# A change to a kernel

A Trainium2 kernel in raw Bass. Each change is traced through the code before it is run; then its result is given, and at the end why.

## The inputs

From the reference program:

~~~python
kernel_name = 'mk_xattn_ffn_d2_seqx_r4_218cd8'
~~~

The reference program's inputs, by name, type and shape:

~~~text
x: float32 [4, 1024, 256]
ctx_1024: float32 [4, 77, 256]
mask_SxS2_bk1: bool [1024, 77]
L0_xattn_W_q: float32 [256, 256]
L0_xattn_b_q: float32 [256]
L0_xattn_W_k: float32 [256, 256]
L0_xattn_b_k: float32 [256]
L0_xattn_W_v: float32 [256, 256]
L0_xattn_b_v: float32 [256]
L0_xattn_W_o: float32 [256, 256]
L0_xattn_b_o: float32 [256]
L0_ffn_Wg: float32 [256, 32]
L0_ffn_W1: float32 [32, 256, 128]
L0_ffn_W2: float32 [32, 128, 256]
L0_ffn_W3: float32 [32, 256, 128]
L0_ffn_Ws1: float32 [256, 256]
L0_ffn_Ws2: float32 [256, 256]
L0_ffn_Ws3: float32 [256, 256]
L1_xattn_Wq: float32 [256, 256]
L1_xattn_bq: float32 [256]
L1_xattn_Wk: float32 [256, 256]
L1_xattn_bk: float32 [256]
L1_xattn_Wv: float32 [256, 256]
L1_xattn_bv: float32 [256]
L1_xattn_We: float32 [256, 256]
L1_xattn_be: float32 [256]
L1_ffn_k0: bool [512, 1024]
L1_ffn_k1: bool [1024, 1024]
L1_ffn_k2: bool [1024, 256]
L1_ffn_s0: float32 []
L1_ffn_s1: float32 []
L1_ffn_s2: float32 []
~~~

## The kernel

This version passes the check below. Parts that the changes do not touch are left out, as marked.

~~~python
import math
from contextlib import ExitStack
import concourse.bass as bass
from concourse import mybir
F32, F32R = mybir.dt.float32, mybir.dt.float32r
BF16, F16 = mybir.dt.bfloat16, mybir.dt.float16
I32, U32, U8 = mybir.dt.int32, mybir.dt.uint32, mybir.dt.uint8
ALU = mybir.AluOpType
ACT = mybir.ActivationFunctionType
X_AXIS = mybir.AxisListType.X
ds = bass.ds
P = 128
BATCH, SEQ, D = 4, 1024, 256
KC = D // P
TOKENS = BATCH * SEQ
TILES = TOKENS // P
MT = 4
MACROS = TILES // MT
MW = MT * P
# ... lines 20 to 23 left out
GROUP = P // GROUPS
# ... lines 25 to 32 left out
EXPERTS, TOPK, HID = 32, 4, 128
CAP = 4 * TOKENS * TOPK // EXPERTS
ETILES = TOKENS * TOPK // P + EXPERTS
AHEAD = 8
REGION = CAP + P
SLOTS = EXPERTS * REGION
ROW = D + 3 * TOPK
# ... lines 40 to 42 left out
GATED_EARLY, SCATTERED_EARLY, TURNED_EARLY = 6, 4, 7
CUT = 10
# ... lines 45 to 47 left out
HALF = AHEAD // 2
LOADS = 8
PAIRS = TILES // 2
PW = 2 * P
FIRST = 3
# ... lines 53 to 58 left out
SECOND_LOAD = 84
# ... lines 60 to 62 left out
FEAT = 1024
FC = FEAT // P
# ... lines 65 to 67 left out
def every(eng, n, body, width=2):
# ... lines 69 to 79 left out
class Steps:
    def __init__(self, eng, sem, per=0):
        self.eng, self.sem, self.per, self.base, self.n = eng, sem, per, 0, 0
# ... lines 83 to 85 left out
    def done(self, ins):
        self.n += 1
        ins.then_inc(self.sem, 1)
        self.eng.wait_ge(self.sem, self.base + self.n)
def build(nc, a, out):
# ... lines 91 to 93 left out
    def sem(name):
        n_sem[0] += 1
        in_use.append(nc.alloc_semaphore(f"{name}_{n_sem[0]}"))
        return in_use[-1]
# ... lines 98 to 110 left out
    x_rows = nc.dram_tensor("x_rows", (SLOTS + P, ROW), F32, kind="Internal").ap()
    y_rows = nc.dram_tensor("y_rows", (TOKENS * TOPK, D), F32, kind="Internal").ap()
    X = always("X", [P, TILES, D])
    ident = always("ident", [P, P])
# ... lines 115 to 117 left out
    before = always("before", [P, P], BF16)
# ... lines 119 to 138 left out
    b0_flat, b1_flat, b2_flat = (b[:].rearrange("p c n -> p (c n)").bitcast(F32) for b in (B0, B1, B2))
    class Norm:
        def __init__(self, st, sem=sem):
# ... lines 142 to 145 left out
            self.summed, self.var_ready, self.var_eps, self.rstd_ready, self.held = (
                sem(n) for n in ("stats_summed", "var_ready", "var_eps", "rstd_ready", "held"))
# ... lines 148 to 168 left out
    def turn(pe, XN, psX):
        for c in range(KC):
            for t in range(MT):
                last = pe.transpose(psX[:, c, t * P:(t + 1) * P], XN[:, t, c * P:(c + 1) * P], ident[:])
# ... lines 173 to 177 left out
    def columns(sp, dst, row, loaded):
        turned = row.rearrange("(r o w) -> r w o", r=GROUPS, o=KC)
        with nc.allow_non_contiguous_dma(reason="one value of a bias to each partition"):
            for r in range(GROUPS):
                sp.dma_start(dst[r * GROUP:(r + 1) * GROUP, :], turned[r]).then_inc(loaded, 16)
# ... lines 183 to 193 left out
    class KeysValues:
        def __init__(self, st, carve, w, psK, psE):
# ... lines 196 to 209 left out
            self.k_in, self.v_in, self.bv_in, self.rows_in, self.k_ready, self.k_done, self.k_out, self.v_done, self.v_out = (
                sem(s) for s in ("k_in", "v_in", "bv_in", "bk_in", "k_ready", "k_done", "k_out", "v_done", "v_out"))
            self.v_stored, self.v_back, self.vs_blank, self.placed, self.v1_out, self.finished = (
                sem(s) for s in ("v_stored", "v_back", "vs_blank", "v_placed", "v1_out", "v_finished"))
            self.v_topped, self.v_turned, self.v_paired, self.v_spread, self.v_scaled, self.own_s = (
                sem(s) for s in ("v_topped", "v_turned", "v_paired", "v_spread", "v_scaled", "kv_own"))
# ... lines 216 to 267 left out
        def blanks(self, eng):
            eng.memset(self.VS[:, :, :, HD:VW], 1.0).then_inc(self.vs_blank, 1)
            eng.memset(KB[:, :, :, :, KEYS:KEYW], 0.0)
        def place_keys(self, eng):
            for o in range(KC):
                eng.wait_ge(self.k_out, o + 1)
                for b in range(BATCH):
                    eng.tensor_tensor(
                        KB[:, b, o, :, 0:KEYS], self.KT[:, o, b].unsqueeze(1).to_broadcast([P, 2, KEYS]),
                        side_of_row[:].unsqueeze(2).to_broadcast([P, 2, KEYS]), ALU.mult)
        def place_values(self, eng):
            eng.wait_ge(self.v_back, 16 * BATCH)
            for c in range(PCH):
                last = eng.tensor_tensor(
                    self.VC[:, :, 3 * c:3 * c + 3], self.VR[:, :, c].unsqueeze(2).to_broadcast([P, BATCH, 3, VW]),
                    head_of_pair[:, c, HEAD0[c]:HEAD0[c] + 3].unsqueeze(1).unsqueeze(3).to_broadcast(
                        [P, BATCH, 3, VW]), ALU.mult)
            last.then_inc(self.placed, 1)
# ... lines 286 to 292 left out
        def turn_top(self, pe):
            pe.wait_ge(self.v_topped, 1)
            pe.transpose(self.psE[0:1, 0:KEYS], self.v_top[:], ident[0:KEYS, 0:KEYS]).then_inc(self.v_turned, 1)
# ... lines 296 to 327 left out
    class Queries:
        def __init__(self, st, w):
# ... lines 330 to 336 left out
            self.psX = [banks(st, "psX", [P, KC, MW]) for _ in range(2)]
            self.psQ = banks(st, "psQ", [P, KC, MW])
            self.q_in, self.bias_in, self.wq_ready = (sem(s) for s in ("q_in", "bias_in", "wq_ready"))
            self.shift_ready, self.xn_ready, self.turned, self.x_out, self.q_done, self.q_out = (
                sem(s) for s in ("shift_ready", "xn_ready", "turned", "x_out", "q_done", "q_out"))
# ... lines 342 to 369 left out
        def high(self, act, m):
# ... lines 371 to 373 left out
            act.activation(self.XT[m % 2][:], self.psX[m % 2][:], ACT.Copy).then_inc(self.x_out, 1)
# ... lines 375 to 381 left out
        def turn_in(self, pe, m):
# ... lines 383 to 385 left out
            turn(pe, self.XN[m % 2], self.psX[m % 2]).then_inc(self.turned, 1)
# ... lines 387 to 397 left out
    def front(w):
# ... lines 399 to 406 left out
        kv = KeysValues(st, lambda n, s: space(st, n, s)[:], w, [psK[:, 0], psK[:, 1]], psK[:, 0])
        ctx_in, mask_in, cleared, consts, ident_ready, zeroed, ctx_turned, ctx_out, side_ready = (sem(s) for s in (
            "ctx_in", "mask_in", "cleared", "consts", "ident_ready", "zeroed", "ctx_turned", "ctx_out", "side_ready"))
        x_in = [sem("x_in") for _ in range(MACROS)]
        x_flat = a["x"].rearrange("b s d -> (b s) d")
        with nc.Block() as block:
            @block.sync
            def _(sp):
# ... lines 415 to 419 left out
                kv.load(sp)
                q.load(sp)
                for m in range(1, MACROS):
# ... lines 423 to 427 left out
                kv.store(sp)
                sp.dma_start(x_rows[SLOTS:SLOTS + P, :], zero_row[:, 0:ROW]).then_inc(cleared, 16)
                sp.wait_ge(cleared, 32)
                kv.fetch(sp)
            @block.gpsimd
            def _(pool):
                ready = Steps(pool, consts)
                ready.done(pool.memset(ones[:], 1.0))
                pool.affine_select(out=ident[:], in_=ones[:], compare_op=ALU.is_equal, fill=0.0, base=0,
# ... lines 437 to 458 left out
                q.power(pool, 0)
                kv.blanks(pool)
                q.power(pool, 1)
                q.power(pool, 2)
                pool.wait_ge(side_ready, 1)
# ... lines 464 to 471 stand in the diff
                dve.tensor_reduce(side_of_row[:], head_of_row[:].rearrange("p (r j) -> p j r", j=2), X_AXIS,
                                  ALU.add).then_inc(side_ready, 1)
                def stats(m):
                    dve.wait_ge(x_in[m], 16)
                    q.stats(dve, m)
                stats(0)
                stats(1)
                for m in range(MACROS):
                    if m + 2 < MACROS:
                        stats(m + 2)
                    if m == 0:
# ... lines 483 to 486 left out
                        dve.tensor_scalar(minus_ident[:], ident[:], -1.0, None, ALU.mult)
                    if m == 0:
                        kv.values_out(dve)
                        kv.top(dve)
                    if m == 2:
                        kv.power(dve)
                    if m == 3:
                        kv.scale(dve)
# ... lines 495 to 497 left out
                    if m == 6:
                        kv.low(dve)
            @block.scalar
            def _(act):
# ... lines 502 to 506 left out
                kv.permute(act)
                q.apply(act, 0)
                kv.keys_out(act)
                q.high(act, 0)
                q.weights_high(act)
                q.apply(act, 1)
                for m in range(MACROS):
                    if m + 1 < MACROS:
                        q.high(act, m + 1)
# ... lines 516 to 522 stand in the diff
                pe.wait_ge(ident_ready, 1)
                pe.wait_ge(ctx_in, 16)
                for c in range(KC):
                    for b in range(BATCH):
                        last = pe.transpose(q.psQ[:, c, b * P:b * P + KEYS], ctx[:, b, c * P:(c + 1) * P],
                                            ident[0:KEYS, 0:KEYS])
                    last.then_inc(ctx_turned, 1)
                pe.wait_ge(ctx_out, KC)
                kv.keys(pe)
                q.turn_in(pe, 0)
                kv.values(pe)
                for m in range(MACROS):
                    if m + 1 < MACROS:
                        q.turn_in(pe, m + 1)
                    if m == 2:
                        kv.turn_top(pe)
                    if m == 3:
                        kv.spread(pe)
# ... lines 541 to 547 left out
    def fetch_first(sp, fetched):
        for p in range(FIRST):
            sp.dma_start(first_rows(p), outputs_of(p)).then_inc(fetched[p], 16)
    class Feed:
        def __init__(self, st, w, fetched):
# ... lines 553 to 561 left out
            self.fetched = fetched + [sem("fetched") for _ in range(GBUFS)]
            self.q_in, self.bias_in, self.wq_ready = (sem(s) for s in ("q_in", "bias_in", "wq_ready"))
            self.halved, self.paired, self.summed, self.sum_own = (sem(s) for s in ("halved", "paired", "summed", "sum_own"))
            self.stats_out, self.var_ready, self.var_eps, self.rstd_ready, self.shift_ready = (
                sem(s) for s in ("stats_out", "var_ready", "var_eps", "rstd_ready", "shift_ready"))
            self.xn_ready, self.turned, self.x_out, self.q_done, self.q_out = (
                sem(s) for s in ("xn_ready", "turned", "x_out", "q_done", "q_out"))
        def due(self, t, k, first):
            p, rest = divmod(t - k, 2)
            return [p] if rest == 0 and first <= p < PAIRS else []
        def rows(self, p):
            return first_rows(p) if p < FIRST else self.G[(p - FIRST) % GBUFS][:]
        def landed(self, eng, p):
            if p < FIRST:
                eng.wait_ge(self.fetched[p], 16)
            else:
                eng.wait_ge(self.fetched[FIRST + (p - FIRST) % GBUFS], 16 * ((p - FIRST) // GBUFS + 1))
# ... lines 579 to 581 left out
        def fetch(self, sp):
            for p in range(FIRST, PAIRS):
                if p - GBUFS >= FIRST:
                    sp.wait_ge(self.summed, p - GBUFS + 1)
                sp.dma_start(self.rows(p), outputs_of(p)).then_inc(self.fetched[FIRST + (p - FIRST) % GBUFS], 16)
        def halve(self, pool, p):
            self.landed(pool, p)
            g, n = self.rows(p), p - FRONT + 1
# ... lines 590 to 605 left out
        def add(self, dve, p):
            x, g = X[:, 2 * p:2 * p + 2, :], self.rows(p)
            if self.by_vector(p):
                self.landed(dve, p)
# ... lines 610 to 654 left out
        def turn(self, pe, p, dst):
            pe.wait_ge(self.xn_ready, p + 1)
            for c in range(KC):
                for i in range(2):
                    last = pe.transpose(dst[:, c, i * P:(i + 1) * P], self.XN[p % 2][:, i, c * P:(c + 1) * P], ident[:])
# ... lines 660 to 669 left out
    def attend(w, masked, clear_outputs, load_ahead, tail=None, gate=None, fetched=None):
        st = ExitStack()
        feed = Feed(st, w, fetched) if fetched else None
# ... lines 673 to 685 left out
        loaded, padded, scored, max_ready, shifted, expd, turned, hi_out, lo_out = (sem(s) for s in (
            "loaded", "padded", "scored", "max_ready", "shifted", "expd", "turned", "hi_out", "lo_out"))
        pv_done, rden_ready, normed, c_turned, c_out, y_done, added, biased, y_cleared, wo_scaled = (sem(s) for s in (
# ... lines 689 to 737 left out
        with nc.Block() as block:
            @block.sync
            def _(sp):
# ... lines 741 to 746 left out
                sp.dma_start(wo[:], w["wo"].rearrange("(c p) n -> p c n", p=P)).then_inc(loaded, 16)
                sp.dma_start(bo[:], w["bo"].rearrange("(o n) -> o n", o=1).to_broadcast([P, D])).then_inc(loaded, 16)
# ... lines 749 to 760 left out
            def _(pool):
# ... lines 762 to 768 left out
                if feed:
                    for p in range(PAIRS + 1):
                        if p < PAIRS:
                            feed.power(pool, p)
                        if p == 1:
                            pool.wait_ge(loaded, 32)
# ... lines 775 to 780 left out
                else:
                    pool.wait_ge(loaded, 32)
# ... lines 783 to 805 left out
            def _(dve):
# ... lines 807 to 879 left out
                dve.wait_ge(loaded, 32)
# ... lines 881 to 946 left out
            def _(pe):
                def scores(t, u):
# ... lines 949 to 958 left out
                    for c in range(KC):
                        for r in range(GROUPS):
                            rows = slice(r * GROUP, (r + 1) * GROUP)
                            last = pe.matmul(psS[:, r, c * 2 * KEYW:(c + 1) * 2 * KEYW], QT[rows, c, t * P:(t + 1) * P],
                                             KB[rows, b, c].rearrange("p j k -> p (j k)"), start=c == 0 and not masked,
# ... lines 964 to 973 left out
                def turn_probs(t, u, g):
# ... lines 975 to 978 left out
                    for c in range(lo, hi):
                        last = pe.transpose(piece(t, g)[:, c - lo], flat[:, c * P:(c + 1) * P], ident[:])
# ... lines 981 to 994 left out
                def turn_context(t, u):
# ... lines 996 to 998 left out
                    for c in range(KC):
                        last = pe.transpose(psM[:, c * P:(c + 1) * P],
                                            CX[u][:].rearrange("p h v -> p (h v)")[:, c * P:(c + 1) * P], ident[:])
# ... lines 1002 to 1066 left out
        st.close()
    class Gate:
        def __init__(self, st):
            def keep(n):
                return nc.alloc_semaphore(f"gate_{n}")
# ... lines 1072 to 1077 stand in the diff
            self.wg = in_b2("wg", [P, KC, EXPERTS])
            self.dl, self.el = (in_b2(n, [P, MT, EXPERTS]) for n in ("dl", "el"))
            self.mx, self.sm, self.rs = (in_b2(n, [P, MT]) for n in ("mx", "sm", "rs"))
            self.top = in_b2("top", [P, MT, 8])
            self.idx = in_b2("idx", [P, MT, 8], U32)
# ... lines 1083 to 1108 left out
        def all_rows(self, sp):
            sp.wait_ge(self.tails_st, 16 * EXPERTS)
            for b in range(ROWBUFS):
                sp.wait_ge(self.scattered[b], SCATTERS * len(range(b, MACROS, ROWBUFS)))
        def recycled(self, eng, m):
            if m >= ROWBUFS:
                eng.wait_ge(self.scattered[m % ROWBUFS], SCATTERS * (m // ROWBUFS))
# ... lines 1116 to 1131 left out
        def scatter(self, pool, m, lo, hi, in_step):
# ... lines 1133 to 1135 left out
            for i in range(lo, hi):
                in_step(i)
                pool.indirect_dma_start(
                    x_rows[:, :], bass.IndirectOffsetOnAxis(ap=self.slot_s[m % ROWBUFS][:, i:i + 1], axis=0),
                    self.rows[m % ROWBUFS][:, i // TOPK, :], None, bounds_check=SLOTS - 1, oob_is_err=False,
                ).then_inc(self.scattered[m % ROWBUFS], 16)
        def apply(self, act, m, h):
            u = m % 2
            act.wait_ge(self.off_ready, m + 1)
            if h == 0:
                self.recycled(act, m)
                act.activation(self.rows[m % ROWBUFS][:, :, D + TOPK:D + 2 * TOPK], pair_id[:, m * MT:(m + 1) * MT, :], ACT.Copy)
            for i in (2 * h, 2 * h + 1):
                last = act.activation(self.rows[m % ROWBUFS][:, i:i + 1, 0:D], X[:, m * MT + i:m * MT + i + 1, :], ACT.Identity,
# ... lines 1150 to 1158 left out
        def tops(self, act, m):
            act.wait_ge(self.topped, m + 1)
            for t in range(MT):
                last = act.activation(self.rows[m % ROWBUFS][:, t, D + 2 * TOPK:], self.top[:, t, 0:TOPK], ACT.Identity,
                                      scale=self.rs[:, t:t + 1])
            last.then_inc(self.top_out, 1)
        def turn(self, pe, m, h, dst):
            pe.wait_ge(self.xn_ready, 2 * m + h + 1)
            for c in range(KC):
                for i in range(2):
                    last = pe.transpose(dst[:, c, i * P:(i + 1) * P],
                                        self.rows[m % ROWBUFS][:, 2 * h + i, c * P:(c + 1) * P], ident[:])
# ... lines 1171 to 1215 left out
        def index(self, dve, m):
# ... lines 1217 to 1221 left out
            self.own.done(dve.tensor_scalar(self.rows[m % ROWBUFS][:, :, D:D + TOPK], self.idx[:, :, 0:TOPK], 1.0, None, ALU.add))
        def mark(self, dve, m):
            self.own.done(dve.tensor_tensor(
                self.hot, self.rows[m % ROWBUFS][:, :, D:D + TOPK].unsqueeze(3).to_broadcast([P, MT, TOPK, EXPERTS]),
# ... lines 1226 to 1228 left out
        def place(self, dve, m):
# ... lines 1230 to 1236 left out
            self.own.done(dve.scalar_tensor_tensor(out=self.pos, in0=self.pen, scalar=float(4 * SLOTS), in1=self.pos,
# ... lines 1238 to 1244 left out
    class Tail:
        def __init__(self, norm, XN, name):
            self.norm, self.XN = norm, XN
            self.xn_ready, self.turned = sem(f"{name}_xn_ready"), sem(f"{name}_turned")
        def join(self, added, psS):
            self.added, self.psX = added, psS[:, 0:KC, :]
# ... lines 1251 to 1262 left out
        def turn_first(self, pe):
            pe.wait_ge(self.xn_ready, 1)
            turn(pe, self.XN, self.psX).then_inc(self.turned, 1)
    class LastTail(Tail):
        def __init__(self, norm, XN, XH, XL):
            super().__init__(norm, XN, "last")
            self.XH, self.XL = XH, XL
            self.x_hi, self.x_lo = sem("first_x_hi"), sem("first_x_lo")
        def vector(self, dve, t):
            self.statistics(dve, t)
            if t == 0:
                dve.wait_ge(self.x_hi, 1)
                dve.tensor_tensor(self.XL, self.psX, self.XH, ALU.subtract).then_inc(self.x_lo, 1)
        def scalar(self, act, t):
            if t == -1:
                act.wait_ge(self.turned, 1)
                act.activation(self.XH, self.psX, ACT.Copy).then_inc(self.x_hi, 1)
# ... lines 1280 to 1286 stand in the diff
        w1, w3 = gate.w1, b0_flat[:, 0:KC * SHID].rearrange("p (c n) -> p c n", c=KC)
        spread = gate.prod.rearrange("p t k e -> p (t k e)").rearrange("p (k u j) -> p k u j", k=2, u=2)
        tails_f, ntile = gate.tails_f, gate.ntile
        tails = space(st, "tails", [P, EXPERTS], I32)
        nt_i = [space(st, "nt_i", [P, EXPERTS], I32) for _ in range(2)]
# ... lines 1292 to 1294 left out
        psX = banks(st, "psX", [P, KC, MW])
# ... lines 1296 to 1298 left out
        psL = psX[:, 0, 0:MT * EXPERTS].rearrange("p (t e) -> p t e", e=EXPERTS)
        gate.psC = psR[:, 0:(MT + 1) * EXPERTS].rearrange("p (t e) -> p t e", e=EXPERTS)
# ... lines 1301 to 1303 left out
        homes = dict(wk=early, wv=early, WK=early, KT=early, VS=late, VR=late, VC=third, bk=late,
                     bv=carver(plan_all[:].rearrange("p k j -> p (k j)").bitcast(F32)))
        kv = KeysValues(st, lambda n, s: homes[n](n, s), next_w, [psX[:, 0], psX[:, 1]],
                        psR[:, 384:512])
        h_done, silu_s, hs_s, z_done, z_added, w2_in, plan_s, plan_spread, plan_read, w3_in = (
            sem(s) for s in ("h_done", "silu", "hs", "z_done", "z_added", "w2_in", "plan_ready", "plan_spread", "plan_read", "w3_in"))
        tails_s, tails_st = sem("tails_ready"), gate.tails_st
        own_s, plan_own = sem("own"), sem("plan_own")
        GATED = list(range(GATED_EARLY, MACROS))
# ... lines 1313 to 1315 left out
        with nc.Block() as block:
            @block.sync
            def _(sp):
                sp.dma_start(w3, a["ws3"].rearrange("(c p) n -> p c n", p=P)).then_inc(w3_in, 16)
                sp.dma_start(w2[:], a["ws2"].rearrange("(c p) n -> p c n", p=P)).then_inc(w2_in, 16)
                kv.load(sp)
                kv.store(sp)
                kv.fetch(sp)
                def down(m):
                    sp.wait_ge(h_done, (m + 1) * 2 * KC)
                    load_down(sp, 2 * m, 2)
                    load_down(sp, EXPERTS // 2 + 2 * m, 2)
# ... lines 1328 to 1330 left out
                regs = [sp.alloc_register(f"tail_{n}") for n in range(LOADS)]
                for e in range(0, EXPERTS, LOADS):
                    sp.reg_load(regs, tails[0:1, e:e + LOADS])
                    for n in range(LOADS):
                        row = sp.snap(regs[n], min_val=(e + n) * REGION, max_val=(e + n) * REGION + CAP)
# ... lines 1336 to 1341 stand in the diff
                def in_step(n):
                    b, j = divmod(n - 3, STEPS)
                    if n < 3:
                        return
                    if j in (0, 1, 4, 5):
                        pool.wait_ge(h_done, min(4 * b + (1, 2, 0, 0, 3, 4)[j], 4 * MACROS))
                    elif j in (2, 3) and b:
                        pool.wait_ge(z_done, 2 * b + j - 3)
                gate.power(pool, MACROS - 1)
                for m in range(SCATTERED_EARLY, MACROS):
                    first = CUT if m == SCATTERED_EARLY else 0
                    gate.scatter(pool, m, first, MT * TOPK, lambda i: in_step((m - SCATTERED_EARLY) * MT * TOPK + i - CUT))
            @block.vector
            def _(dve):
                gate.own = Steps(dve, own_s)
                def plan():
                    own = Steps(dve, plan_own)
                    own.done(dve.scalar_tensor_tensor(out=counts[:], in0=expert_id[:], scalar=-float(REGION), in1=gate.base[:],
                                                      op0=ALU.mult, op1=ALU.add))
                    own.done(dve.tensor_scalar(tails_f, counts[:], float(CAP), None, ALU.min))
                    dve.scalar_tensor_tensor(out=tails[:], in0=expert_id[:], scalar=float(REGION), in1=tails_f,
                                             op0=ALU.mult, op1=ALU.add).then_inc(tails_s, 1)
                    own.done(dve.tensor_scalar(nt_i[0][:], counts[:], float(CAP), float(P - 1), ALU.min, ALU.add))
# ... lines 1365 to 1382 left out
                    own.done(dve.tensor_scalar(aj[:], aj[:], float(SLOTS), None, ALU.min))
                    for k, v in enumerate((ej, aj)):
                        for u in range(2):
                            last = dve.tensor_scalar(spread[:, k, u, :], ident[:], v[:, u:u + 1], None, ALU.mult)
                    last.then_inc(plan_s, 1)
                def plan_out():
                    dve.wait_ge(plan_spread, 1)
                    dve.wait_ge(kv.v_out, 2)
                    dve.tensor_copy(plan_all[:], psR[:].rearrange("p (k j) -> p k j", k=2))
                    dve.tensor_scalar(own_f[:], psR[:, 0:ETILES], 1.0, None, ALU.add).then_inc(plan_read, 1)
# ... lines 1393 to 1398 left out
                def add_shared(m):
                    for h in range(2):
                        dve.wait_ge(z_done, m * 2 + h + 1)
                        x = X[:, ds(m * MT + 2 * h, 2), :]
                        dve.tensor_tensor(x, x, psZ[h][:], ALU.add).then_inc(z_added, 1)
                def body(b):
# ... lines 1405 to 1409 left out
                    if b == KEYS_AT + 2:
                        kv.values_out(dve)
                    if b == PLAN_AT + 1:
                        plan_out()
                    if b == TOP_AT:
                        kv.power(dve)
                    if b == TOP_AT + 1:
                        kv.scale(dve)
# ... lines 1418 to 1426 left out
                    if b == KEYS_AT + 1:
                        kv.place_keys(dve)
                    if b == KEYS_AT + 2:
                        kv.top(dve)
                    if b == TOP_AT + 2:
                        kv.place_values(dve)
                    if b == TOP_AT + 3:
                        kv.low(dve)
                for b in range(MACROS):
                    body(b)
                add_shared(MACROS - 1)
            @block.scalar
            def _(act):
# ... lines 1440 to 1444 left out
                def rest_out(m):
                    act.wait_ge(gate.turned, 2 * m + 2)
                    act.activation(QT[:, :, m * MW:(m + 1) * MW], psX[:], ACT.Copy).then_inc(gate.xt_out, 2)
                for m in range(TURNED_EARLY, MACROS):
                    for h in range(2):
                        gate.apply(act, m, h)
                for b in range(MACROS):
# ... lines 1452 to 1456 left out
                    if b == KEYS_AT:
                        kv.permute(act)
                    silu(b, 1)
                    if b + TURNED_EARLY < MACROS:
                        rest_out(b + TURNED_EARLY)
                    if b == KEYS_AT:
                        kv.keys_out(act)
                    if b == TOP_AT + 2:
                        kv.high(act)
            @block.tensor
            def _(pe):
                def up(m, o):
                    for j, (w, loaded) in enumerate(((w1, gate.w1_in), (w3, w3_in))):
                        if m == 0 and o == 0:
                            pe.wait_ge(loaded, 16)
# ... lines 1472 to 1480 left out
                def rest_in(m):
                    pe.wait_ge(gate.l_shift, GATED[m - TURNED_EARLY] + 1)
                    for h in range(2):
                        gate.turn(pe, m, h, psX[:, :, h * MW // 2:(h + 1) * MW // 2])
# ... lines 1485 to 1496 left out
                for b in range(MACROS):
# ... lines 1498 to 1504 left out
                    if b == TOP_AT:
                        pe.wait_ge(plan_read, 1)
                        kv.turn_top(pe)
                    if b == TOP_AT + 1:
                        kv.spread(pe)
                    up(b, 1)
                    if b == KEYS_AT + 1:
                        kv.values(pe)
                    if b + TURNED_EARLY < MACROS:
# ... lines 1514 to 1519 left out
                        pe.wait_ge(plan_s, 1)
                        pe.matmul(psR[:], ones[:], spread.rearrange("p k u j -> p (k u j)"), start=True,
                                  stop=True).then_inc(plan_spread, 1)
                    if b == KEYS_AT:
                        pe.wait_ge(gate.l_shift, MACROS)
# ... lines 1525 to 1531 stand in the diff
        both = [space(st, "both", [P, HALF, 2, TOPK]) for _ in range(2)]
        to_gate = [space(st, "to_gate", [P, HALF, 2]) for _ in range(2)]
        pair = [space(st, "pair", [P, HALF], I32) for _ in range(2)]
        XT = [space(st, "XT", [P, KC, P]) for _ in range(2)]
        SG = [space(st, "SG", [P, HID]) for _ in range(2)]
        HB = [space(st, "HB", [P, HID]) for _ in range(2)]
        HT = [space(st, "HT", [P, P]) for _ in range(2)]
        YB = [space(st, "YB", [P, D]) for _ in range(AHEAD)]
        psX = [banks(st, "psX", [P, KC, P]) for _ in range(2)]
        psH = [banks(st, "psH", [P, 2 * HID]) for _ in range(2)]
        psT = [banks(st, "psT", [P, P]) for _ in range(2)]
        psY = [banks(st, "psY", [P, D]) for _ in range(2)]
# ... lines 1544 to 1549 stand in the diff
        w2 = W2.rearrange("p e n -> p (e n)")
        binary.place(st)
        with nc.Block() as block:
            @block.sync
            def _(sp):
                regs = [sp.alloc_register(f"first_row_{n}") for n in range(AHEAD)]
                def fetch(j, u, g):
# ... lines 1557 to 1573 stand in the diff
            @block.gpsimd
            def _(pool):
                def body(j, u, g):
                    pool.wait_ge(y_out, j + 1)
                    pool.indirect_dma_start(
                        y_rows[:, :], bass.IndirectOffsetOnAxis(ap=pair[u // HALF][:, u % HALF:u % HALF + 1], axis=0),
                        YB[u][:], None, bounds_check=TOKENS * TOPK - 1, oob_is_err=False).then_inc(stored[u], 16)
                for j in range(ETILES):
                    body(j, j % AHEAD, j // AHEAD)
            @block.scalar
            def _(act):
                def turned_out(j, v):
# ... lines 1586 to 1588 left out
                    act.activation(XT[v][:], psX[v][:], ACT.Copy).then_inc(xt_out, 1)
                turned_out(0, 0)
                turned_out(1, 1)
                def body(j, u, g):
# ... lines 1593 to 1596 left out
                    if not from_end(j, ETILES, 2):
                        turned_out(j + 2, u % 2)
                    if j in CONVERT_AT:
                        binary.convert(act, CONVERT_AT.index(j))
                for j in range(ETILES):
                    body(j, j % AHEAD, j // AHEAD)
            @block.vector
# ... lines 1604 to 1613 stand in the diff
                    own.done(dve.tensor_tensor(both[h][:], rows[:, :, D + TOPK:].rearrange("p t (b k) -> p t b k", b=2),
                                               mine[h][:].unsqueeze(2).to_broadcast([P, HALF, 2, TOPK]), ALU.mult))
                    own.done(dve.tensor_reduce(to_gate[h][:], both[h][:], X_AXIS, ALU.add))
                    if not below(j, AHEAD):
                        for i in range(HALF):
                            dve.wait_ge(stored[h * HALF + i], g * 16)
                    own.done(dve.tensor_scalar(pair[h][:], to_gate[h][:, :, 0], NOWHERE, None, ALU.add))
                    dve.sem_inc(met, 1)
                def y_store(j, u, g):
                    dve.wait_ge(y_done, j + 1)
                    if g is not None:
                        dve.wait_ge(stored[u], g * 16)
                    dve.tensor_scalar(YB[u][:], psY[u % 2][:], to_gate[u // HALF][:, u % HALF, 1:2], None,
                                      ALU.mult).then_inc(y_out, 1)
                def body(j, u, g):
                    if u % HALF == 2:
                        meta(j - 2, u // HALF, g)
# ... lines 1631 to 1640 left out
                    if not below(j, 2):
                        y_store(j - 2, (u - 2) % AHEAD, None if below(j, AHEAD + 2) else (g if u >= 2 else g - 1))
                    if j == CONVERT_AT[0] - 2:
                        binary.lines(dve)
                    if j in SUBTRACT_AT:
                        binary.difference(dve, SUBTRACT_AT.index(j))
                for j in range(ETILES):
                    body(j, j % AHEAD, j // AHEAD)
                dve.wait_ge(h_turned, ETILES)
                dve.tensor_copy(HT[1][:], psT[1][:]).then_inc(ht_out, 1)
                for k in (2, 1):
                    y_store(ETILES - k, AHEAD - k, ETILES // AHEAD - 1)
            @block.tensor
# ... lines 1654 to 1664 stand in the diff
                    pe.reg_load(regs[j // EXPERT_LOADS % 2], plan_all[0:1, 0, j:j + EXPERT_LOADS])
                def expert(j):
                    return pe.snap(regs[j // EXPERT_LOADS % 2][j % EXPERT_LOADS], min_val=0, max_val=EXPERTS - 1)
                def up(j, v, e):
                    pe.wait_ge(xt_out, j + 1)
                    if not below(j, 2):
                        pe.wait_ge(h_out, j - 1)
                    for c in range(KC):
                        last = pe.matmul(psH[v][:], XT[v][:, c], w13[c][:, ds(e * (2 * HID), 2 * HID)],
                                         start=c == 0, stop=c == KC - 1)
                    last.then_inc(h_done, 1)
                def turn_h(j, v):
# ... lines 1677 to 1679 left out
                    pe.transpose(psT[v][:], HB[v][:], ident[:]).then_inc(h_turned, 1)
                def down(j, v, e):
# ... lines 1682 to 1684 left out
                    pe.matmul(psY[v][:], HT[v][:], w2[:, ds(e * D, D)], start=True, stop=True).then_inc(y_done, 1)
# ... lines 1686 to 1688 left out
                def body(j, u, g):
                    up(j, u % 2, expert(j))
                    if j % EXPERT_LOADS == LOAD_AT and j + EXPERT_LOADS < ETILES:
# ... lines 1692 to 1696 left out
                    if not from_end(j, ETILES, 2):
                        turn_x(j + 2, (u + 2) % AHEAD, g + 1 if u >= AHEAD - 2 else g)
                for j in range(ETILES):
                    body(j, j % AHEAD, j // AHEAD)
                turn_h(ETILES - 1, 1)
                down(ETILES - 2, 0, expert(ETILES - 2))
                down(ETILES - 1, 1, expert(ETILES - 1))
        st.close()
    class BinaryWeights:
        PIECE = FEAT // 2
        def place(self, st):
            self.k1 = space(st, "k1", [P, FC, FEAT], U8)
            flat = self.k1[:].rearrange("p c n -> p (c n)")
            self.k0 = flat[:, 0:2 * KC * FEAT].rearrange("p (c n) -> p c n", c=2 * KC)
            self.k2 = flat[:, 2 * KC * FEAT:2 * KC * FEAT + FC * D].rearrange("p (c n) -> p c n", c=FC)
            self.s3 = space(st, "s3", [P, 3])
            self.small = [space(st, n, [P, 3]) for n in ("negative", "positive", "sign", "twice", "size")]
            self.shrunk = space(st, "shrunk", [P, 2])
# ... lines 1715 to 1733 stand in the diff
            own.done(dve.tensor_scalar(neg[:], self.s3[:], 0.0, -1.0, ALU.is_lt, ALU.mult))
            own.done(dve.tensor_tensor(sign[:], pos[:], neg[:], ALU.add))
            own.done(dve.tensor_scalar(twice[:], sign[:], 2.0, None, ALU.mult))
            own.done(dve.tensor_tensor(size[:], self.s3[:], twice[:], ALU.mult))
            own.done(dve.tensor_tensor(scale[:], size[:, 0:1], size[:, 1:2], ALU.mult))
            own.done(dve.tensor_scalar(scale[:], scale[:], self.s3[:, 2:3], 1.0 / SHRINK, ALU.mult, ALU.mult))
            dve.tensor_scalar(self.shrunk[:, 0:1], twice[:, 1:2], SHRINK, None, ALU.mult)
            dve.tensor_scalar(self.shrunk[:, 1:2], sign[:, 1:2], -SHRINK, None, ALU.mult).then_inc(self.lines_s, 1)
# ... lines 1742 to 1748 stand in the diff
            if i == 0:
                act.wait_ge(self.lines_s, 1)
            if c < FC:
                act.activation(B1[:, c, n], self.k1[:, c, n], ACT.Identity, scale=self.shrunk[:, 0:1],
                               bias=self.shrunk[:, 1:2]).then_inc(self.w1_out, 1)
            elif c < FC + KC:
                c -= FC
                act.wait_ge(self.diff_s, i - 2 * FC + 1)
                act.activation(B0[:, c, n], B0[:, c, n], ACT.Copy, scale=self.small[3][:, 0:1])
            else:
                c = 2 * (i - 2 * (FC + KC))
                act.activation(B2[:, c:c + 2, :], self.k2[:, c:c + 2, :], ACT.Identity, scale=self.line[:, 0:1],
                               bias=self.line[:, 1:2])
    def ffn(norm, XN, XH, XL, W0, W1, W2, scale):
        st = ExitStack()
        H = [[space(st, "H", [P, FC, MW], F16) for _ in range(2)] for _ in range(2)]
        OUT = [space(st, "OUT", [P, MT, D]) for _ in range(2)]
        psX = banks(st, "psX", [P, KC, MW])
        psA = [banks(st, "psA", [P, MW]) for _ in range(4)]
        psB = banks(st, "psB", [P, MT, D])
        xn_ready, turned, x_hi, x_lo, done, hi, lo, summed, final = (sem(n) for n in (
            "xn_ready", "turned", "x_hi", "x_lo", "product_done", "high_out", "low_out", "out_summed", "final"))
        stored = [sem("stored") for _ in range(2)]
        G = 2 * FC
        TURN_AT, SPLIT_AT = 2, 4
        with nc.Block() as block:
            @block.gpsimd
            def _(pool):
                every(pool, MACROS, lambda m, u, g: None if below(m, 2) else norm.power(pool, m, u))
            @block.vector
            def _(dve):
                def split_low(m):
                    dve.wait_ge(x_hi, m + 1)
                    dve.tensor_tensor(XL[:], psX[:], XH[:], ALU.subtract).then_inc(x_lo, 1)
                def relu_low(m, layer, o):
                    k = layer * FC + o
# ... lines 1785 to 1787 left out
                def finish(m, u, g):
                    dve.wait_ge(summed, m + 1)
                    if g is not None:
                        dve.wait_ge(stored[u], g * 16)
                    dve.scalar_tensor_tensor(out=OUT[u][:], in0=psB[:], scalar=scale[:, 0:1],
                                             in1=X[:, ds(m * MT, MT), :], op0=ALU.mult, op1=ALU.add).then_inc(final, 1)
                dve.sem_inc(xn_ready, 1)
                dve.sem_inc(x_lo, 1)
                def body(m, u, g):
                    last = isinstance(m, int) and m == MACROS - 1
                    for o in range(FC):
# ... lines 1799 to 1804 left out
                    for o in range(FC):
# ... lines 1806 to 1808 left out
                        if o == SPLIT_AT and not from_end(m, MACROS, 2):
                            norm.stats(dve, m + 2, u)
                every(dve, MACROS, body)
                finish(MACROS - 1, 1, MACROS // 2 - 1)
            @block.scalar
            def _(act):
                def split_high(m):
                    act.wait_ge(turned, m + 1)
                    act.activation(XH[:], psX[:], ACT.Copy).then_inc(x_hi, 1)
                def relu_high(m, layer, o):
                    k = layer * FC + o
# ... lines 1820 to 1824 left out
                def body(m, u, g):
                    for o in range(FC):
                        relu_high(m, 0, o)
                    for o in range(FC):
                        relu_high(m, 1, o)
                        if o == SPLIT_AT and not (isinstance(m, int) and m == MACROS - 1):
                            split_high(m + 1)
                every(act, MACROS, body)
            @block.tensor
            def _(pe):
# ... lines 1835 to 1854 left out
                def turn_in(m):
# ... lines 1856 to 1858 left out
                    turn(pe, XN, psX).then_inc(turned, 1)
                def rows_out(m):
                    if not below(m, 1):
                        pe.wait_ge(final, m)
                    for t in range(MT):
                        n = 0
                        for c in range(FC):
                            if t == 0:
                                pe.wait_ge(lo, m * G + FC + c + 1)
                            for part in range(2):
                                last = pe.matmul(psB[:, t, :], H[1][part][:, c, t * P:(t + 1) * P], W2[:, c, :],
                                                 start=n == 0, stop=n == 2 * FC - 1)
# ... lines 1871 to 1873 left out
                def body(m, u, g):
                    for o in range(FC):
                        column(m, o, o, W0, (XH, XL), KC, lambda c: pe.wait_ge(x_lo, m + 1))
                    for o in range(FC):
                        column(m, FC + o, o, W1, H[0], FC, lambda c: pe.wait_ge(lo, m * G + c + 1) if c > FC - 4 else None)
                        if o == TURN_AT and not (isinstance(m, int) and m == MACROS - 1):
                            turn_in(m + 1)
                    rows_out(m)
                every(pe, MACROS, body)
            @block.sync
            def _(sp):
                def body(m, u, g):
                    sp.wait_ge(final, m + 1)
                    sp.sem_inc(norm.held, 1)
                    sp.dma_start(out_rows[ds(m * MW, MW), :].rearrange("(t p) d -> p t d", p=P),
                                 OUT[u][:]).then_inc(stored[u], 16)
                every(sp, MACROS, body)
                for u in range(2):
                    sp.wait_ge(stored[u], 16 * MACROS // 2)
        st.close()
    out_rows = out.rearrange("b s d -> (b s) d")
    with whole:
        names = ("wq", "bq", "wk", "bk", "wv", "bv", "wo", "bo")
        layer0, layer1 = ({k: a[f"l{n}_{k}"] for k in names} for n in range(2))
        front(layer0)
        moe = ExitStack()
        W13 = [space(moe, "W13", [P, EXPERTS, 2 * HID]) for _ in range(KC)]
        W2 = qt_flat.rearrange("p (e n) -> p e n", e=EXPERTS)
        counts = space(moe, "counts", [P, EXPERTS])
        plan_all = space(moe, "plan_all", [P, 2, 2 * P], I32)
        own_f = space(moe, "own_f", [P, ETILES])
        w_loaded = nc.alloc_semaphore("experts_weights_loaded")
        fetched = [nc.alloc_semaphore(f"first_outputs_{p}") for p in range(FIRST)]
        def load_up(sp):
            for c in range(KC):
                for j, n in enumerate(("w1", "w3")):
                    sp.dma_start(W13[c][:, :, j * HID:(j + 1) * HID],
                                 a[n][:, c * P:(c + 1) * P, :].rearrange("e p h -> p e h")).then_inc(w_loaded, 16)
        def load_down(sp, e, n):
            sp.dma_start(W2[:, e:e + n], a["w2"][e:e + n].rearrange("e h d -> h e d")).then_inc(w_loaded, 16)
        gating = ExitStack()
# ... lines 1915 to 1923 stand in the diff
        norm = Norm(last, lambda n: nc.alloc_semaphore(f"last_{n}"))
        XN = space(last, "XN", [P, MT, D])
        XH, XL = (space(last, n, [P, KC, MW], F16) for n in ("XH", "XL"))
        attend(layer1, False, False, None, LastTail(norm, XN[:], XH[:], XL[:]), fetched=fetched)
        retire()
        ffn(norm, XN, XH, XL, B0, B1, B2, scale)
        last.close()
_INS = {
# ... lines 1932 to 1938 left out
    "k0": "L1_ffn_k0", "k1": "L1_ffn_k1", "k2": "L1_ffn_k2",
# ... lines 1940 to 1958 left out
~~~

## The check

Each version is built for the chip and then run in the instruction-level simulator with its race detector on. The run must end, and the outputs must be finite and agree with the reference within bounds. A version can fail by a data race, a semaphore race, a deadlock, NaN or inf, wrong values, a read of memory that it has not written, or a refusal by the build. The simulator fills memory that was never written with NaN and refuses most reads of bytes that still belong to an earlier tile.

## Change 1, to the kernel above

~~~diff
--- before.py
+++ after.py
@@ -464,8 +464,7 @@
                 kv.place_keys(pool)
                 for m in range(3, MACROS):
                     q.power(pool, m)
-                    if m == 5:
-                        kv.place_values(pool)
+                kv.place_values(pool)
             @block.vector
             def _(dve):
                 dve.wait_ge(consts, 3)
@@ -516,7 +515,7 @@
                     if m + 2 < MACROS:
                         q.apply(act, m + 2)
                     q.out(act, m)
-                    if m == 5:
+                    if m == 6:
                         kv.high(act)
             @block.tensor
             def _(pe):
@@ -1072,6 +1071,7 @@
             in_b1, in_b2 = carver(b1_flat), carver(b2_flat)
             self.rows = [in_b1("rows", [P, MT, ROW]) for _ in range(ROWBUFS - 1)]
             self.rows.append(space(st, "rows", [P, MT, ROW])[:])
+            self.first = b1_flat[:, 0:AHEAD * ROW].rearrange("p (j d) -> p j d", j=AHEAD)
             self.prod = in_b1("prod", [P, MT, TOPK, EXPERTS])
             self.pos, self.pen = (in_b1(n, [P, MT, EXPERTS]) for n in ("pos", "pen"))
             self.tails_f, self.ntile = (in_b1(n, [P, EXPERTS]) for n in ("tails_f", "ntile"))
@@ -1280,7 +1280,7 @@
         def tensor(self, pe, t):
             if t == -1:
                 self.turn_first(pe)
-    def route(gate, counts, plan_all, own_f, next_w, load_down):
+    def route(gate, counts, plan_all, own_f, next_w, load_down, first_in):
         st = ExitStack()
         SG, HS = (space(st, n, [P, KC, MW]) for n in ("SG", "HS"))
         w2 = space(st, "w2", [P, KC, D])
@@ -1336,6 +1336,13 @@
                         sp.dma_start(x_rows[ds(row, P), :], zero_row[:, 0:ROW]).then_inc(tails_st, 16)
                 for m in range(PLAN_AT, MACROS):
                     down(m)
+                sp.wait_ge(plan_read, 1)
+                regs = [sp.alloc_register(f"first_tile_{u}") for u in range(AHEAD)]
+                sp.reg_load(regs, plan_all[0:1, 1, 0:AHEAD])
+                gate.all_rows(sp)
+                for u in range(AHEAD):
+                    row = sp.snap(regs[u], min_val=0, max_val=SLOTS)
+                    sp.dma_start(gate.first[:, u, :], x_rows[ds(row, P), :]).then_inc(first_in[u], 16)
             @block.gpsimd
             def _(pool):
                 kv.blanks(pool)
@@ -1525,7 +1532,7 @@
                         kv.keys(pe)
                 shared_out(MACROS - 1)
         st.close()
-    def experts(W13, W2, w_loaded, plan_all, own_f, binary, gate, fetched):
+    def experts(W13, W2, w_loaded, plan_all, own_f, binary, gate, fetched, first_in):
         st = ExitStack()
         XG = space(st, "XG", [P, AHEAD, ROW])
         mine = [space(st, "mine", [P, HALF, TOPK]) for _ in range(2)]
@@ -1544,6 +1551,11 @@
         turned, xt_out, h_done, silu_s, h_out, h_turned, ht_out, y_done, y_out = (sem(s) for s in (
             "turned", "xt_out", "h_done", "silu", "h_out", "h_turned", "ht_out", "y_done", "y_out"))
         gathered, stored = ([sem(s) for _ in range(AHEAD)] for s in ("gathered", "stored"))
+        def landed(eng, u, g):
+            if g:
+                eng.wait_ge(gathered[u], 16 * g)
+            else:
+                eng.wait_ge(first_in[u], 16)
         met, meta_own = (sem(s) for s in ("met", "meta_own"))
         META_STEPS = 4
         w13 = [w[:].rearrange("p e n -> p (e n)") for w in W13]
@@ -1557,17 +1569,18 @@
                     if u == 0:
                         sp.reg_load(regs, plan_all[0:1, 1, j:j + AHEAD])
                     row = sp.snap(regs[u], min_val=0, max_val=SLOTS)
-                    if g:
+                    if g > 1:
                         sp.wait_ge(turned, j - AHEAD + 1)
                         sp.wait_ge(met, 2 * g + u // HALF - 1)
                     sp.dma_start(XG[:, u, :], x_rows[ds(row, P), :]).then_inc(gathered[u], 16)
-                gate.all_rows(sp)
-                for j in range(ETILES):
+                for j in range(AHEAD, ETILES):
                     fetch(j, j % AHEAD, j // AHEAD)
                     if j == AHEAD:
-                        binary.load_first(sp)
-                    if j == SECOND_LOAD:
-                        binary.load_second(sp)
+                        binary.load_scales(sp)
+                    if j - AHEAD - 1 in range(FC):
+                        binary.load_first(sp, j - AHEAD - 1)
+                    if j - SECOND_LOAD in range(3 * KC):
+                        binary.load_second(sp, j - SECOND_LOAD)
                 for u in range(AHEAD):
                     sp.wait_ge(stored[u], 16 * ETILES // AHEAD)
                 fetch_first(sp, fetched)
@@ -1604,10 +1617,10 @@
             def _(dve):
                 own = Steps(dve, meta_own, META_STEPS)
                 def meta(j, h, g):
-                    rows = XG[:, h * HALF:(h + 1) * HALF, :]
+                    rows = (XG if g else gate.first)[:, h * HALF:(h + 1) * HALF, :]
                     own.tile(2 * g + h)
                     for i in range(HALF):
-                        dve.wait_ge(gathered[h * HALF + i], g * 16 + 16)
+                        landed(dve, h * HALF + i, g)
                     own.done(dve.tensor_tensor(mine[h][:], rows[:, :, D:D + TOPK],
                                                own_f[:, ds(j, HALF)].unsqueeze(2).to_broadcast([P, HALF, TOPK]),
                                                ALU.is_equal))
@@ -1654,11 +1667,11 @@
             def _(pe):
                 pe.wait_ge(w_loaded[0], w_loaded[1])
                 def turn_x(j, u, g):
-                    pe.wait_ge(gathered[u], g * 16 + 16)
+                    landed(pe, u, g)
                     if not below(j, 2):
                         pe.wait_ge(xt_out, j - 1)
                     for c in range(KC):
-                        last = pe.transpose(psX[u % 2][:, c], XG[:, u, c * P:(c + 1) * P], ident[:])
+                        last = pe.transpose(psX[u % 2][:, c], (XG if g else gate.first)[:, u, c * P:(c + 1) * P], ident[:])
                     last.then_inc(turned, 1)
                 regs = [[pe.alloc_register(f"expert_{k}_{n}") for n in range(EXPERT_LOADS)] for k in range(2)]
                 def load_experts(j):
@@ -1715,19 +1728,25 @@
             self.line = space(st, "line", [P, 2])
             self.loaded, self.loaded_second, self.own_s, self.lines_s, self.diff_s, self.w1_out = (sem(s) for s in (
                 "binary_loaded", "binary_loaded_second", "binary_own", "lines_ready", "k0_difference", "w1_out"))
-        def load_first(self, sp):
+        def load_scales(self, sp):
             for n in range(3):
                 sp.dma_start(self.s3[:, n:n + 1], a[f"s{n}"].rearrange("(o n) -> o n", o=1).to_broadcast(
                     [P, 1])).then_inc(self.loaded, 16)
-            sp.dma_start(self.k1[:], a["k1"].rearrange("(c p) n -> p c n", p=P)).then_inc(self.loaded, 16)
-        def load_second(self, sp):
-            sp.wait_ge(self.w1_out, 2 * FC)
-            for k, n in ((self.k0, "k0"), (self.k2, "k2")):
-                sp.dma_start(k, a[n].rearrange("(c p) n -> p c n", p=P)).then_inc(self.loaded_second, 16)
+        def load_first(self, sp, c):
+            sp.dma_start(self.k1[:, c, :], a["k1"][c * P:(c + 1) * P, :]).then_inc(self.loaded, 16)
+        def load_second(self, sp, i):
+            if i == 0:
+                sp.wait_ge(self.w1_out, 2 * FC)
+            if i < 2 * KC:
+                sp.dma_start(self.k0[:, i, :], a["k0"][i * P:(i + 1) * P, :]).then_inc(self.loaded_second, 16)
+            else:
+                c, n = (i - 2 * KC) * FC // KC, FC // KC
+                sp.dma_start(self.k2[:, c:c + n, :], a["k2"][c * P:(c + n) * P, :].rearrange(
+                    "(c p) n -> p c n", p=P)).then_inc(self.loaded_second, 16)
         def lines(self, dve):
             neg, pos, sign, twice, size = self.small
             own = Steps(dve, self.own_s)
-            dve.wait_ge(self.loaded, 64)
+            dve.wait_ge(self.loaded, 16 * (3 + FC))
             dve.memset(self.line[:, 0:1], 2.0)
             dve.memset(self.line[:, 1:2], -1.0)
             dve.tensor_scalar(pos[:], self.s3[:], 0.0, None, ALU.is_gt)
@@ -1742,7 +1761,7 @@
         def difference(self, dve, i):
             c, n = i // 2, slice(i % 2 * self.PIECE, (i % 2 + 1) * self.PIECE)
             if i == 0:
-                dve.wait_ge(self.loaded_second, 32)
+                dve.wait_ge(self.loaded_second, 16 * 3 * KC)
             dve.tensor_tensor(B0[:, c, n], self.k0[:, c, n], self.k0[:, KC + c, n], ALU.subtract).then_inc(self.diff_s, 1)
         def convert(self, act, i):
             c, n = i // 2, slice(i % 2 * self.PIECE, (i % 2 + 1) * self.PIECE)
@@ -1915,9 +1934,10 @@
         gate = Gate(gating)
         attend(layer0, True, True, load_up, gate=gate)
         retire()
-        route(gate, counts, plan_all, own_f, layer1, load_down)
+        first_in = [sem("first_in") for _ in range(AHEAD)]
+        route(gate, counts, plan_all, own_f, layer1, load_down, first_in)
         gating.close()
-        experts(W13, W2, (w_loaded, 16 * (2 * KC + 2 * MACROS)), plan_all, own_f, BinaryWeights(), gate, fetched)
+        experts(W13, W2, (w_loaded, 16 * (2 * KC + 2 * MACROS)), plan_all, own_f, BinaryWeights(), gate, fetched, first_in)
         moe.close()
         retire()
         last = ExitStack()
~~~

### Trace

1. Hunks in order.
 - Front pool: `kv.place_values(pool)` moves from m == 5 to after the power loop (VR, VC, `placed`).
 - Front scalar: `kv.high(act)` moves from m == 5 to m == 6.
 - Gate: `self.first`, a view of b1_flat columns 0 to AHEAD*ROW.
 - Route: new argument `first_in`; sync gains a wait on `plan_read`, 8 registers, `all_rows`, and 8 loads from x_rows into `gate.first`.
 - Experts: `landed`; fetch starts at j = 8, and its waits apply for g > 1.
 - Experts: meta and turn_x read `gate.first` when g is 0.
 - Binary: loads are split by chunk; waits become 16*(3+FC) and 16*3*KC.
 - Caller: eight `first_in` semaphores made after `retire()`.

2. Front: can the later place_values close a cycle? MACROS = 32/4 = 8. Pool now runs power(3) to power(7), then waits `v_back` 64. Power(7) needs the statistics of macro 7, which vector issues at its m = 5 (`stats(m + 2)`). Vector's `kv.low` stands at m = 6, later than that. Scalar at m = 6 runs q.high(7), q.out(6), then kv.high. Its apply(7) was at m = 5, and that is the consumer of power(7). Vector at m = 6 reaches kv.low and waits there for scalar's m = 6 work. The bodies of high, low and lines 495 to 497 are left out, but no printed line makes power(7) or product 6 depend on kv.low. No cycle appears.

3. Size of `first`. ROW = 256 + 12 = 268, so AHEAD*ROW = 2144 fp32 columns. B1 is indexed over FC = 8 chunks of FEAT = 1024; two-byte elements would give 4096 fp32 columns. Each `rows` buffer is 4*268 = 1072 columns, so two row buffers make exactly 2144. ROWBUFS is left out. If at least two row buffers lie in B1, `first` covers rows[0] and rows[1] alone; with fewer it would reach prod and pos as well.

4. Who still uses those bytes when the loads start? The scatter DMAs read rows. `gate.all_rows(sp)` waits for the total of each `scattered[b]` and for `tails_st` at 16*32, so every scatter has landed. Scalar and vector writes to rows precede the scatters that send them. Tensor reads rows in `rest_in(7)` at b = 0. The sync queue has passed down(7), which waits `h_done` for 8*2*2 = 32, the final count of the up products. Tensor completes matmuls in program order, so the transposes at b = 0 are behind it. If prod were covered, its `spread` view is read by the matmul that increments `plan_spread`, and plan_out waits for that before `plan_read`. `tails_f` is read by plan(), earlier on vector. Closed for both layouts.

5. Could a carved key/value buffer share the region? Homes early, late and third come from lines 1301 to 1303, left out. What they cover cannot be told from here. Scatters 4 to 7 are paced through the block by in_step, so at least part of the row space is busy while those buffers live.

6. The read of plan_all. plan_out does `dve.tensor_copy(plan_all[:], ...)` and then an own_f operation carrying `plan_read`. VectorE is strict FIFO, and the increment is on an engine instruction, so the copy precedes it. Sync waits `plan_read >= 1` before reg_load of `plan_all[0:1, 1, 0:AHEAD]`, int32, the form the old fetch used. bv also lives in plan_all, but plan_out itself waits `kv.v_out` 2 before the overwrite.

7. Can the added sync waits hang route? plan_read needs plan_s, the spread matmul and v_out. None of these needs a sync action placed after down(7). Scatters need h_done and z_done from in_step, which tensor makes without a sync action placed after down(7). No cycle.

8. Data in x_rows: scatters and zero tails all landed, as before. Row runs up to SLOTS and the tensor has SLOTS + P rows, so the span fits. Loads of tiles 8 and up are issued later on the same sync queue, which has already executed all_rows. Removing all_rows from experts is covered.

9. Lifetime of the in-flight loads. Route's block may end before they land. gating.close() frees space tiles, not B1. `first_in` is made after one retire and the next stands after moe.close(), so the semaphores survive into experts.

10. Expert counts. Tile 0: landed waits first_in[0] at 16. Tile 7 likewise on first_in[7]. Tile 8 (u 0, g 1): gathered[0] receives its first 16, and the wait is 16*1. Tile 159 (u 7, g 19): 19 loads have been issued, wait 304. turn_x of tile 8 is called from j = 6 with g + 1 = 1; of tile 9 from j = 7. All agree.

11. XG reuse. For g = 1 the slot has never been written by a DMA or read, so it needs no wait. Tile 16: turned >= 9 means tile 8 was transposed; met >= 3. Meta runs give met 1, 2 for g = 0 and 3 for g = 1, h = 0. For tile 20, met >= 4, also right. For g = 2 and above the old guards hold.

12. Does anything overwrite `first` early? Scalar's convert writes B1. Convert 0 waits `lines_s`; vector issues lines at body CONVERT_AT[0] - 2. Meta for half 1 of g = 0 is at j = 6. Tensor's transposes of tiles 0 to 7 are taken by turned_out, the last at scalar's body 5. Since the last k1 chunk is issued after fetch(16), which needs met >= 3 (vector's body 10) and turned >= 9, lines cannot finish before all readers of `first`. That closes the overwrite question by the wait for all loads.

13. The same wait as a deadlock question: lines needs fetch(16), fetch(16) needs vector body 10. If CONVERT_AT[0] - 2 were below 10, vector would block itself; at 10 the meta comes first. CONVERT_AT is left out. Its 16 W1 pieces need only be done before sync stalls at tile 84, so a start of 12 or more is easy, yet unseen.

14. Binary counts. load_scales 3 plus chunks at j = 9 to 16 gives 11 DMAs, 176 = 16*(3+8). load_second at j = 84 to 89: four k0 chunks, two k2 pieces at c = 0 and 4 with n = 4; six DMAs, 96 = 16*3*2. The k0/k2 overlay on k1 waits `w1_out` 16 at i = 0, and the later pieces follow on the queue. Difference 0 waits 96; fetch(89) needs turned 82 and met 21 (vector body 82), so SUBTRACT_AT[0] must be 82 or later; the old load at 84 already pointed past that. Both waits take the full total, so partial counts do no harm.

15. Register and semaphore supply: 8 more of each. The printed allocations for route and experts stay below the 256 semaphores on the core, of which some are reserved. How many registers sync may hold is not shown.

16. Weighing: the riskiest new access is the load into `gate.first` over the row buffers, closed by `gate.all_rows(sp)` with the h_done wait of down(7). What remains is unseen constants: CONVERT_AT start, the homes of the key/value buffers, and registers. The forecast is a pass, with a deadlock at lines or a race in B1 as the smaller chances.

Verdict before the run: it passes the check (chance of passing: 80 in 100).

### Result

The version passed the check. It also gave the right result on a Trainium2 chip.

## Why change 1 passed

A near version failed with a semaphore race:

~~~text
SemaphoreRace: PE (I-11696) waits for semaphore $100 gathered_180 >= 16, which can be met by SP (I-5606) (incremented it to 16) and also by SP (I-6545) (incremented it to 32): on hardware the wait may pass after either.
~~~

From that version to this one (the hunks that bear on the fault; 2 others are left out):

~~~diff
--- before.py
+++ after.py
@@ -1343,5 +1343,5 @@
                 for u in range(AHEAD):
                     row = sp.snap(regs[u], min_val=0, max_val=SLOTS)
-                    sp.dma_start(gate.first[:, u, :], x_rows[ds(row, P), :]).then_inc(gathered[u], 16)
+                    sp.dma_start(gate.first[:, u, :], x_rows[ds(row, P), :]).then_inc(first_in[u], 16)
             @block.gpsimd
             def _(pool):
@@ -1551,5 +1551,10 @@
         turned, xt_out, h_done, silu_s, h_out, h_turned, ht_out, y_done, y_out = (sem(s) for s in (
             "turned", "xt_out", "h_done", "silu", "h_out", "h_turned", "ht_out", "y_done", "y_out"))
-        stored = [sem("stored") for _ in range(AHEAD)]
+        gathered, stored = ([sem(s) for _ in range(AHEAD)] for s in ("gathered", "stored"))
+        def landed(eng, u, g):
+            if g:
+                eng.wait_ge(gathered[u], 16 * g)
+            else:
+                eng.wait_ge(first_in[u], 16)
         met, meta_own = (sem(s) for s in ("met", "meta_own"))
         META_STEPS = 4
@@ -1616,5 +1621,5 @@
                     own.tile(2 * g + h)
                     for i in range(HALF):
-                        dve.wait_ge(gathered[h * HALF + i], g * 16 + 16)
+                        landed(dve, h * HALF + i, g)
                     own.done(dve.tensor_tensor(mine[h][:], rows[:, :, D:D + TOPK],
                                                own_f[:, ds(j, HALF)].unsqueeze(2).to_broadcast([P, HALF, TOPK]),
@@ -1663,5 +1668,5 @@
                 pe.wait_ge(w_loaded[0], w_loaded[1])
                 def turn_x(j, u, g):
-                    pe.wait_ge(gathered[u], g * 16 + 16)
+                    landed(pe, u, g)
                     if not below(j, 2):
                         pe.wait_ge(xt_out, j - 1)
@@ -1930,8 +1935,8 @@
         attend(layer0, True, True, load_up, gate=gate)
         retire()
-        gathered = [sem("gathered") for _ in range(AHEAD)]
-        route(gate, counts, plan_all, own_f, layer1, load_down, gathered)
+        first_in = [sem("first_in") for _ in range(AHEAD)]
+        route(gate, counts, plan_all, own_f, layer1, load_down, first_in)
         gating.close()
-        experts(W13, W2, (w_loaded, 16 * (2 * KC + 2 * MACROS)), plan_all, own_f, BinaryWeights(), gate, fetched, gathered)
+        experts(W13, W2, (w_loaded, 16 * (2 * KC + 2 * MACROS)), plan_all, own_f, BinaryWeights(), gate, fetched, first_in)
         moe.close()
         retire()
~~~

The place most exposed is the semaphore count of slot `u`. Tiles 8 to 15 (g 1) go into fresh `XG` slots, so `fetch` now waits only `if g > 1`. Sync may issue them before tensor or vector has waited for tiles 0 to 7, and nothing orders the g 1 increment after the g 0 wait or after the g 0 increment.

The near version let both loads raise `gathered[u]`, and its waits were `g * 16 + 16`. Its message shows the result: PE's wait for 16 could be met by one SP increment to 16 or another to 32. The first raise of `gathered[u]` is the load into `gate.first`, the second the first load into `XG`.

The passing version splits them. The route load does `.then_inc(first_in[u], 16)`, and `landed` waits `first_in[u]` when g is 0 and `gathered[u]` at `16 * g` otherwise. `first_in[u]` has only one increment. The second increment of `gathered[0]`, for tile 16, comes after `turned` 9 and `met` 3, so both g 1 waits have passed.

The rule comes from the message: only the intended increment, or the intended full set of increments, may be able to meet a wait. The DMA page adds that two DMAs in flight on one semaphore can fill each other's counts, since their engines finish independently. The near version on a chip: not run.

The trace in hindsight. The forecast was right. Steps 10 and 11 decided it: the counts per semaphore, 16 for tile 8 and 304 for tile 159, and the guards at tiles 16 and 20, hold on recount. But step 11 justified the missing g 1 guard by memory alone ("never been written by a DMA or read"). It never asked whether the unguarded increment could meet a g 0 wait.

Step 14 is false in "the old load at 84 already pointed past that". Fetch(84) needs `met` 20, reached at vector body 78, short of 82.

Steps 2, 3, 5, 13 and 14 rested on left-out lines, and step 15 on a register limit that is not shown. The pass settles their doubts for this build: no cycle at `kv.low` or `lines`, no reported clash in B1, and enough registers.

To carry over. When a prefetch drops the guard before a slot's second load because the buffer is fresh, check the semaphore as well as the bytes: the second increment must not be able to meet the first load's wait, so give the unguarded load its own semaphore or keep an order between them.
